# A change to a kernel

A Trainium2 kernel in raw Bass. Each change is traced through the code before it is run; then its result is given, and at the end why.

## The inputs

The reference program's inputs, by name, type and shape:

~~~text
x: float32 [2, 512, 128]
ctx_1024: float32 [2, 32, 128]
mask_BxS2_ik0: int32 [2, 32]
L0_xattn_Wq: float32 [128, 128]
L0_xattn_bq: float32 [128]
L0_xattn_Wk: float32 [128, 128]
L0_xattn_bk: float32 [128]
L0_xattn_Wv: float32 [128, 128]
L0_xattn_bv: float32 [128]
L0_xattn_Wo: float32 [128, 128]
L0_xattn_bo: float32 [128]
L0_ffn_shared_w1: float32 [512, 128]
L0_ffn_shared_b1: float32 [512]
L0_ffn_shared_w2: float32 [128, 512]
L0_ffn_shared_b2: float32 [128]
L0_ffn_router_w: float32 [8, 128]
L0_ffn_router_b: float32 [8]
L0_ffn_spec_w1: float32 [8, 512, 128]
L0_ffn_spec_b1: float32 [8, 512]
L0_ffn_spec_w2: float32 [8, 128, 512]
L0_ffn_spec_b2: float32 [8, 128]
~~~

## The kernel

This version passes the check below. Parts that the changes do not touch are left out, as marked.

~~~python
from contextlib import ExitStack
import concourse.bass as bass
from concourse import mybir
ALU = mybir.AluOpType
ACT = mybir.ActivationFunctionType
F32 = mybir.dt.float32
F32R = mybir.dt.float32r
I32 = mybir.dt.int32
U32 = mybir.dt.uint32
AX_X = mybir.AxisListType.X
P = 128
HEADS, HD = 16, 8
NEG = -1e30
EPS = 1e-5
# ... lines 15 to 20 stand in the diff
    HK = HEADS * KEYS
    T = S // P
    NT = B * T
    NE = experts.shape[0]
    R = NE - 1
    F = experts.shape[2] // 2
    FC = F // P
    HC = HK // P
    HG = P // KEYS
    VC = HG * (HD + 1)
    SCALE = float(HD) ** -0.5
    C_CTX4 = C_CTX + B * KEYS
    C_BQ = C_CTX4 + B * P
    C_BK = C_BQ + 1
    C_WR = C_BQ + 2
# ... lines 36 to 39 left out
    assert params.shape[1] == C_B2 + NE and S == 512 and D == P and HK == 512
    assert B == 2 and HALF % 2 == 1 and (LAST - HALF - 1) % 2 == 0
    combt_dram = nc.dram_tensor("combt_scratch", [R, B, S], F32, kind="Internal").ap()
    def slot(e):
        return e % 2 if e else 2
    with ExitStack() as ctx:
# ... lines 46 to 49 left out
        par = sb("par", [P, C_B2 + NE])
        rowb = sb("rowb", [P, rows.shape[1]])
        maskb = sb("maskb", [P, B * KEYS], I32)
        ident = sb("ident", [P, P])
        headmask = sb("headmask", [P, HEADS, KEYS])
# ... lines 55 to 57 left out
        xin = sb("xin", [P, B, T, P])
        xb = sb("xb", [P, B, T, P])
        x2 = sb("x2", [P, B, T, P])
        xn = sb("xn", [P, B, T, P])
        stats = sb("stats", [P, T, 6])
        mv = sb("mv", [P, 2, B, T, 2])
        vareps = sb("vareps", [P, 2, B, T])
        rstd = sb("rstd", [P, 2, B, T])
        xt0 = sb("xt0", [P, B, T * P])
        q_hi = sb("q_hi", [P, B, T * P], F32R)
        q_lo = sb("q_lo", [P, B, T * P], F32R)
# ... lines 69 to 71 left out
        kbd_hi = sb("kbd_hi", [P, B, HEADS, KEYS], F32R)
        kbd_lo = sb("kbd_lo", [P, B, HEADS, KEYS], F32R)
# ... lines 74 to 80 left out
        rowmax = sb("rowmax", [P, 2, HEADS])
        probs = sb("probs", [P, T, HK])
        probt = sb("probt", [P, 2, HK])
        rrow = sb("rrow", [P, 2, HEADS])
        on = sb("on", [P, 2, P])
        ont = sb("ont", [P, 2, P])
        xt_hi = sb("xt_hi", [P, B, T * P], F32R)
        xt_lo = sb("xt_lo", [P, B, T * P], F32R)
# ... lines 89 to 101 left out
        combb = sb("combb", [P, 2, B, S])
# ... lines 103 to 106 left out
        h_full = sb("h_full", [P, FC, B * S])
        h_hi = sb("h_hi", [P, FC, B * S], F32R)
        h_lo = sb("h_lo", [P, FC, B * S], F32R)
        scaled = sb("scaled", [P, B, S])
        acc = sb("acc", [P, B, S])
        fin = sb("fin", [P, B, T, P])
        ps = [ctx.enter_context(nc.psum_tensor(f"ps{i}", [P, 1024], F32)) for i in range(4)]
        def bank(i):
            return ps[i // 2][:, 512 * (i % 2):512 * (i % 2) + 512]
# ... lines 116 to 122 stand in the diff
            sem("params_in"), sem("biases_in"), sem("rows_in"), sem("mask_in"))
        x_in = [sem(f"x_in{b}") for b in range(B)]
        ident_ready, headmask_ready, groupmask_ready, neghalf_ready, iota_ready, ones_ready = (
            sem("ident_ready"), sem("headmask_ready"), sem("groupmask_ready"), sem("neghalf_ready"),
            sem("iota_ready"), sem("ones_ready"))
# ... lines 128 to 133 left out
        st_done = [sem(f"ln{k}_stats") for k in range(2)]
        mv_done = [sem(f"ln{k}_meanvar") for k in range(2)]
# ... lines 136 to 138 left out
        tr_done = [sem(f"ln{k}_transposed") for k in range(2)]
        xt0_done, q_psum, qhi_done, qlo_done = sem("xt0_done"), sem("q_psum"), sem("qhi_done"), sem("qlo_done")
        xhi_done, xlo_done = sem("xhi_done"), sem("xlo_done")
        scores_done, max_done, shift_done, exp_done = (
            sem("scores_done"), sem("max_done"), sem("shift_done"), sem("exp_done"))
        ptr_done, probt_done, o_done, recip_done, on_done, ot_done, ont_done, y_done, x2_done = (
            sem("ptr_done"), sem("probt_done"), sem("o_done"), sem("recip_done"), sem("on_done"),
            sem("ot_done"), sem("ont_done"), sem("y_done"), sem("x2_done"))
# ... lines 147 to 151 left out
        combt_psum, combt_ready = sem("combt_psum"), sem("combt_ready")
# ... lines 153 to 155 left out
        w_in = [sem(f"w_in{s}") for s in range(3)]
        whi_done = [sem(f"w{n + 1}hi_done") for n in range(2)]
        wlo_done = [sem(f"w{n + 1}lo_done") for n in range(2)]
        b1_ready = sem("b1_ready")
        up_done, gelu_done, hhi_done, hlo_done, down_done = (
# ... lines 161 to 166 stand in the diff
            return 2 * (HALF - 1) + 2 * (e - HALF) + b + 1
        HALVES = [(e, b) for b in range(B) for e in range(HALF)]
        SCALED = {(e, b): b * (HALF - 1) + e for e, b in HALVES}
        block = ctx.enter_context(nc.Block())
        @block.sync
        def _(sp):
            sp.dma_start(xin[:, 0], x[0].rearrange("(p t) d -> p t d", t=T)).then_inc(x_in[0], 16)
            sp.dma_start(xin[:, 1], x[1].rearrange("(p t) d -> p t d", t=T)).then_inc(x_in[1], 16)
            def load_weights(e, s):
                sp.dma_start(wst[:, s], experts[e]).then_inc(w_in[s], 16)
            def load_comb(e, s):
                sp.dma_start(combb[:, s], combt_dram[e - 1].partition_broadcast(P)).then_inc(comb_in[s], 16)
            for e in range(HALF):
# ... lines 180 to 195 stand in the diff
                e = i * 2 + HALF
                for j in range(2):
                    sp.wait_ge(wlo_done[1], e + j + 1)
                    load_weights(e + j + 2, 1 - j)
                    sp.wait_ge(scaled_done, scaled_after(e + j - 1, 1))
                    load_comb(e + j + 1, j)
            sp.wait_ge(scaled_done, scaled_after(LAST - 2, 1))
            load_comb(LAST, 0)
            for b in range(B):
                sp.wait_ge(fin_done, b + 1)
                sp.dma_start(out[b].rearrange("(p t) d -> p t d", t=T), fin[:, b]).then_inc(out_stored, 16)
            sp.wait_ge(out_stored, 16 * B)
        @block.gpsimd
        def _(pool):
            pool.memset(ident[:], 0.0).then_inc(ident_ready, 1)
# ... lines 211 to 218 left out
            pool.affine_select(out=ident[:], in_=ident[:], compare_op=ALU.not_equal, fill=1.0, base=0,
                               pattern=[[-1, P]], channel_multiplier=1).then_inc(ident_ready, 1)
            keep(headmask[:], headmask_ready, 1, 0, [[-HD, HEADS], [0, KEYS]], 1)
            keep(headmask[:], headmask_ready, 2, HD - 1, [[HD, HEADS], [0, KEYS]], -1)
# ... lines 223 to 229 left out
            def block_k(b):
                for part, source in ((kbd_hi, k_hi), (kbd_lo, k_lo)):
                    pool.tensor_tensor(part[:, b], headmask[:],
                                       source[:, b * KEYS:(b + 1) * KEYS].unsqueeze(1)
                                       .broadcast_to([P, HEADS, KEYS]), ALU.mult).then_inc(kbd_ready, 1)
            def mask_row(b):
                pool.tensor_scalar(maskrow[:, b].rearrange("p (h k) -> p h k", h=HEADS),
                                   isvalid[0:1, b * KEYS:(b + 1) * KEYS].unsqueeze(1)
                                   .broadcast_to([1, HEADS, KEYS]),
                                   -NEG, NEG, ALU.mult, ALU.add).then_inc(maskrow_ready, 1)
            def add_bo(b):
                pool.wait_ge(rows_in, 16)
                pool.wait_ge(x_in[b], 16)
                pool.tensor_tensor(xb[:, b], xin[:, b],
                                   rowb[:, R_BO:R_BO + P].unsqueeze(1).broadcast_to([P, T, P]),
                                   ALU.add).then_inc(xb_ready, 1)
            def split_w_lo(e, s, n):
                part = slice(n * F, (n + 1) * F)
                pool.wait_ge(whi_done[n], e + 1)
                pool.tensor_tensor(w_lo[s][:, part], wst[:, s, part], w_hi[s][:, part].bitcast(F32),
                                   ALU.subtract).then_inc(wlo_done[n], 1)
            def accumulate(b, n, before):
# ... lines 252 to 254 left out
                pool.tensor_tensor(acc[:, b], acc[:, b], scaled[:, b], ALU.add).then_inc(acc_done, 1)
# ... lines 256 to 266 left out
            split_w_lo(0, slot(0), 0)
            add_bo(1)
            split_w_lo(1, slot(1), 0)
            rstd_of(1, 0)
            split_w_lo(2, slot(2), 0)
            rstd_of(1, 1)
# ... lines 273 to 286 stand in the diff
                    split_w_lo(e + j + 2, 1 - j, 0)
                    split_w_lo(e + j + 1, j, 1)
                    for b in range(B):
                        accumulate(b, scaled_after(e + j, b), scaled_after(e + j - 1, b))
            split_w_lo(LAST, 0, 1)
            for e in (LAST - 1, LAST):
                for b in range(B):
                    accumulate(b, scaled_after(e, b), scaled_after(e - 1, b))
        @block.scalar
        def _(act):
# ... lines 297 to 308 stand in the diff
                act.activation(probs[:, i % T], probs[:, i % T], ACT.Exp).then_inc(exp_done, 1)
            def copy_probt(i):
                act.wait_ge(ptr_done, i + 1)
                if i >= 2:
                    act.wait_ge(o_done, i - 1)
                act.activation(probt[:, i % 2], bank(TB), ACT.Copy).then_inc(probt_done, 1)
            def copy_ont(i):
# ... lines 316 to 325 stand in the diff
            def copy_combt(b):
                act.wait_ge(combt_psum, b + 1)
                act.activation(combt[:, b], bank(TB)[0:R], ACT.Copy).then_inc(combt_ready, 1)
            def gelu_half(u, f):
                e, b = HALVES[u]
                src = bank(f % 2)
# ... lines 332 to 344 stand in the diff
                act.activation(b1cur[:, s], par[:, bass.ds(C_B1 + e * FC, FC)], ACT.Copy).then_inc(b1_ready, 1)
            def gelu(e, s, f):
                src = ps[f % 2][:]
# ... lines 348 to 375 stand in the diff
                        copy_combt(0)
                    if (u, f) == (1, 3):
                        xt_high(1)
                    if (u, f) == (2, 1):
                        router_tanh(1)
                    if (u, f) == (3, 1):
                        copy_combt(1)
            take_b1(HALF, 1)
            for f in range(FC):
                gelu(HALF, 1, f)
            take_b1(HALF + 1, 0)
            with act.Fori(0, (LAST - HALF - 1) // 2) as i:
                e = i * 2 + HALF
                for j in range(2):
                    for f in range(FC):
                        gelu(e + j + 1, j, f)
                    take_b1(e + j + 2, 1 - j)
            for f in range(FC):
                gelu(LAST, 0, f)
# ... lines 395 to 406 stand in the diff
                dve.wait_ge(rs_done[k], b + 1)
                for t in range(T):
                    dve.tensor_scalar(xn[:, b, t], src[:, b, t], mv[:, k, b, t, 0:1], rstd[:, k, b, t:t + 1],
# ... lines 410 to 420 stand in the diff
                dve.tensor_reduce(rowmax[:, i % 2], sc, AX_X, ALU.max).then_inc(max_done, 1)
                dve.wait_ge(max_done, i + 1)
                if i >= T:
                    dve.wait_ge(ptr_done, i - T + 1)
                dve.tensor_tensor(heads(probs[:, i % T]), sc,
# ... lines 426 to 432 stand in the diff
                if i >= 2:
                    dve.wait_ge(ot_done, i - 1)
                dve.tensor_tensor(on[:, i % 2].rearrange("p (h d) -> p h d", h=HEADS), o[:, :, 0:HD],
                                  rrow[:, i % 2].unsqueeze(2).broadcast_to([P, HEADS, HD]),
                                  ALU.mult).then_inc(on_done, 1)
# ... lines 438 to 448 stand in the diff
                if isinstance(e, int) and e < HALF:
                    dve.wait_ge(w_in[s], 16)
                else:
                    dve.wait_ge(w_in[s], e * 8 + (8 if s == 1 else 0))
                    dve.wait_ge((up_done, down_done)[n], FC * (e + 2))
                dve.tensor_copy(w_hi[s][:, part], wst[:, s, part]).then_inc(whi_done[n], 1)
            def route_top(b):
                dve.wait_ge(logit_psum, b + 1)
                lg = bank(TB)[:, 0:2 * T * R].rearrange("p (t e) -> p t e", t=T)
                dve.tensor_tensor(loghi[:, b], lg[:, :, 0:R],
                                  rowb[:, R_BR:R_BR + R].unsqueeze(1).broadcast_to([P, T, R]),
                                  ALU.add).then_inc(loghi_ready, 1)
                dve.wait_ge(loghi_ready, b + 1)
                dve.tensor_tensor(logits[:, b], lg[:, :, R:2 * R], loghi[:, b], ALU.add).then_inc(logit_ready, 1)
                dve.wait_ge(logit_ready, b + 1)
                for t in range(T):
                    dve.max(top8[:, b, t], logits[:, b, t]).then_inc(top_ready, 1)
                dve.wait_ge(top_ready, T * (b + 1))
                dve.tensor_tensor(gap[:, b], top8[:, b, :, 1], top8[:, b, :, 0], ALU.subtract).then_inc(gap_ready, 1)
                for t in range(T):
                    dve.max_index(idx8[:, b, t], top8[:, b, t], logits[:, b, t]).then_inc(idx_ready, 1)
            def route_weights(b):
                dve.wait_ge(idx_ready, T * (b + 1))
                dve.tensor_copy(idxf[:, b], idx8[:, b, :, 0:2]).then_inc(idxf_ready, 1)
                dve.wait_ge(tanh_ready, b + 1)
                for n, sign in enumerate((-0.5, 0.5)):
                    dve.tensor_scalar(w12[:, b, :, n], tanhgap[:, b], sign, 0.5, ALU.mult,
                                      ALU.add).then_inc(w12_ready, 1)
                dve.wait_ge(idxf_ready, b + 1)
                dve.tensor_tensor(hot[:, b],
                                  iota8[:].unsqueeze(1).unsqueeze(1).broadcast_to([P, T, 2, R]),
                                  idxf[:, b].unsqueeze(3).broadcast_to([P, T, 2, R]),
                                  ALU.is_equal).then_inc(hot_ready, 1)
                dve.wait_ge(w12_ready, 2 * (b + 1))
                dve.wait_ge(hot_ready, b + 1)
                dve.tensor_tensor(hotw[:, b], hot[:, b], w12[:, b].unsqueeze(3).broadcast_to([P, T, 2, R]),
                                  ALU.mult).then_inc(hotw_ready, 1)
# ... lines 486 to 492 stand in the diff
            dve.wait_ge(k_ready, 1)
            dve.tensor_copy(k_hi[:].bitcast(F32R), k_full[:]).then_inc(khi_ready, 1)
            dve.wait_ge(khi_ready, 1)
# ... lines 496 to 502 stand in the diff
            dve.tensor_reduce(anyvalid[:], isvalid[:].rearrange("p (b k) -> p b k", b=B), AX_X,
# ... lines 504 to 509 stand in the diff
                dve.tensor_tensor(vb[:, b], bank(MB[0])[:, b * P:(b + 1) * P], rowb[:, R_BV:R_BV + P],
                                  ALU.add).then_inc(vb_ready, 1)
            dve.wait_ge(groupmask_ready, 3)
            dve.wait_ge(any_ready, 1)
            for b in range(B):
# ... lines 515 to 520 left out
            dve.wait_ge(groupany_ready, B)
            for b in range(B):
                for c in range(HC):
                    dve.tensor_tensor(vaug[:, b, c, :, 0:HD],
# ... lines 525 to 561 stand in the diff
            def start_sum(b, u):
                dve.wait_ge(down_done, FC * (u + 1))
                dve.tensor_scalar(acc[:, b], bank(DB[u]), par[:, C_B2:C_B2 + 1], None,
                                  ALU.add).then_inc(acc_init, 1)
            def weigh_half(u):
                e, b = HALVES[u]
                dve.wait_ge(down_done, FC * (u + 1))
                dve.wait_ge(half_comb_in[e, b], 16)
                if e > 1:
                    dve.wait_ge(acc_done, SCALED[e, b] - 1)
                dve.scalar_tensor_tensor(out=scaled[:, b], in0=bank(DB[u]), scalar=par[:, C_B2 + e:C_B2 + e + 1],
                                         in1=combb[:, e % 2, b], op0=ALU.add, op1=ALU.mult).then_inc(scaled_done, 1)
# ... lines 574 to 598 stand in the diff
                b2 = par[:, bass.ds(C_B2 + e, 1)]
                dve.wait_ge(down_done, FC * (unit(e) + 1))
                dve.wait_ge(comb_in[s], e * 8 - (8 if s == 1 else 16))
                for b in range(B):
# ... lines 603 to 611 stand in the diff
                e = i * 2 + HALF
                for j in range(2):
                    h_low(e + j + 1, 0)
                    split_w_hi(e + j + 2, 1 - j, 0)
                    split_w_hi(e + j + 1, j, 1)
                    for f in range(1, FC):
                        h_low(e + j + 1, f)
                    weigh(e + j, 1 - j)
            h_low(LAST, 0)
            split_w_hi(LAST, 0, 1)
            for f in range(1, FC):
                h_low(LAST, f)
            weigh(LAST - 1, 1)
            weigh(LAST, 0)
            for b in range(B):
                dve.wait_ge(back_done, b + 1)
                dve.tensor_tensor(fin[:, b].rearrange("p t d -> p (t d)"), bank(b),
                                  x2[:, b].rearrange("p t d -> p (t d)"), ALU.add).then_inc(fin_done, 1)
# ... lines 630 to 648 stand in the diff
                    pe.wait_ge(shift_done, i - 1)
                qh, ql = (a[:, b, t * P:(t + 1) * P] for a in (q_hi, q_lo))
                kh, kl = (a[:, b].rearrange("p h k -> p (h k)") for a in (kbd_hi, kbd_lo))
                o = bank(SB[i % 2])
# ... lines 653 to 656 left out
            def transpose_probs(i):
                pe.wait_ge(exp_done, i + 1)
                if i >= 1:
                    pe.wait_ge(probt_done, i)
                for c in range(HC):
                    mm = pe.transpose(bank(TB)[:, c * P:(c + 1) * P], probs[:, i % T, c * P:(c + 1) * P], ident[:])
# ... lines 663 to 685 stand in the diff
                    mm = pe.matmul(o, xt_hi[:, b, t * P:(t + 1) * P], wr2[:], start=False, stop=True)
                mm.then_inc(logit_psum, 1)
            def transpose_comb(b):
                pe.wait_ge(comb_ready, b + 1)
                for t in range(T):
                    mm = pe.transpose(bank(TB)[0:R, t * P:(t + 1) * P], comb[:, b, t], ident[:])
                mm.then_inc(combt_psum, 1)
            def up_half(u, f):
                e, b = HALVES[u]
                if f == 0:
# ... lines 696 to 705 stand in the diff
                pe.matmul(bank(f % 2), wh, xt_hi[:, b], start=False, stop=True).then_inc(up_done, 1)
            def down_half(u, f):
# ... lines 708 to 719 stand in the diff
                        pe.wait_ge(acc_init, B)
# ... lines 721 to 733 stand in the diff
                              stop=last).then_inc(down_done, 1)
# ... lines 735 to 741 stand in the diff
                    pe.matmul(o, wl, xt_hi[:, b], start=True, stop=False)
                    pe.matmul(o, wh, xt_lo[:, b], start=False, stop=False)
                    mm = pe.matmul(o, wh, xt_hi[:, b], start=False, stop=True)
                mm.then_inc(up_done, 1)
            def down(e, s, f):
# ... lines 747 to 753 stand in the diff
                    hh, hl = (h[:, f, b * S:(b + 1) * S] for h in (h_hi, h_lo))
                    pe.matmul(o, wl, hh, start=(f == 0), stop=False)
                    pe.matmul(o, wh, hl, start=False, stop=False)
                    mm = pe.matmul(o, wh, hh, start=False, stop=(f == FC - 1))
                mm.then_inc(down_done, 1)
            pe.wait_ge(params_in, 16)
            pe.matmul(bank(MB[1])[:, 0:B * KEYS], par[:, C_WK:C_WK + P],
                      par[:, C_CTX:C_CTX + B * KEYS], start=True, stop=True).then_inc(k_psum, 1)
            for b in range(B):
                mm = pe.matmul(bank(MB[0])[:, b * P:(b + 1) * P], par[:, C_CTX4 + b * P:C_CTX4 + (b + 1) * P],
                               par[:, C_WV:C_WV + P], start=True, stop=True)
# ... lines 765 to 777 stand in the diff
                if 3 <= s < NT + 3:
                    project_out(s - 3)
                if 1 <= s <= NT:
                    attend(s - 1)
                if 2 <= s < NT + 2:
                    transpose_on(s - 2)
                if s < NT:
                    transpose_probs(s)
            for s in range(T + 4):
                attention_step(s)
            transpose_norm(1, 0)
# ... lines 789 to 797 stand in the diff
            for u in range(1, 2 * HALF):
# ... lines 799 to 808 stand in the diff
                    up_half(u, f)
# ... lines 810 to 816 stand in the diff
                e = i * 2 + HALF
                for j in range(2):
                    for f in range(FC):
                        up(e + j + 1, j, f)
# ... lines 821 to 826 left out
            for b in range(B):
                pe.wait_ge(acc_done, scaled_after(LAST, b))
                for t in range(T):
                    mm = pe.transpose(bank(b)[:, t * P:(t + 1) * P], acc[:, b, t * P:(t + 1) * P], ident[:])
                mm.then_inc(back_done, 1)
# ... lines 832 to 871 left out
~~~

## The check

Each version is built for the chip and then run in the instruction-level simulator with its race detector on. The run must end, and the outputs must be finite and agree with the reference within bounds. A version can fail by a data race, a semaphore race, a deadlock, NaN or inf, wrong values, a read of memory that it has not written, or a refusal by the build. The simulator fills memory that was never written with NaN and refuses most reads of bytes that still belong to an earlier tile. The race detector takes semaphore waits and drains, with what follows from them, as order. Queue order serves between TensorE's matmuls and transposes, except in the row-tile case below; on another engine it does not order a compute instruction's write after an earlier compute instruction's read, whatever the distance. It also counts as data races, when nothing orders them, two engines on one PSUM bank and 32-partition quadrant, reads included; two matmuls from different row tiles of one tiling mode into one bank and quadrant; and two Pool instructions in which different Q7 cores both read or both write the same 16 partitions, the cores being counted from each operand's start partition. A wait on an engine's compute instruction covers its earlier compute instructions. Most reads of SBUF or PSUM bytes last written under another tensor's name are refused, padding included.

## Change 1, to the kernel above

~~~diff
--- before.py
+++ after.py
@@ -15,6 +15,7 @@
 C_WK, C_WV, C_WQ, C_WO = 0, P, 2 * P, 3 * P
 C_CTX = 4 * P
 HALF = 3
+PLAIN = 1
 def xattn_moe_kernel(nc, x, params, rows, mask, experts, out):
     B, S, D = x.shape
     KEYS = mask.shape[1] // B
@@ -116,7 +117,8 @@
         QB = (1, 2)
         SB = (3, 4)
         TB = 5
-        MB = (6, 7)
+        NB = (0, 4)
+        MB = (6, 7, 2)
         O_, OT_, Y_ = slice(0, HC * VC), slice(256, 384), slice(384, 512)
         DB = (2, 2, 2, 4, 5, 4)
         params_in, biases_in, rows_in, mask_in = (
@@ -161,6 +163,7 @@
             sem("up_done"), sem("gelu_done"), sem("hhi_done"), sem("hlo_done"), sem("down_done"))
         acc_init, scaled_done, acc_done = sem("acc_init"), sem("scaled_done"), sem("acc_done")
         back_done, fin_done, out_stored = sem("back_done"), sem("fin_done"), sem("out_stored")
+        HALVE = (slice(0, S // 2), slice(S // 2, S))
         def unit(e):
             return e + HALF
         def scaled_after(e, b):
@@ -180,16 +183,18 @@
                 load_weights(e, slot(e))
             sp.dma_start(par[:, C_B1:C_B2 + NE], params[:, C_B1:C_B2 + NE]).then_inc(biases_in, 16)
             for b in range(B):
+                if b == 1:
+                    for e in (HALF, HALF + 1):
+                        sp.wait_ge(wlo_done[1], e - 1)
+                        if PLAIN > e - 2:
+                            sp.wait_ge(down_done, FC * (e - 1))
+                        load_weights(e, e % 2)
                 sp.wait_ge(combt_ready, b + 1)
                 sp.dma_start(combt_dram[:, b], combt[:, b]).then_inc(combt_stored[b], 16)
                 sp.wait_ge(combt_stored[b], 16)
                 for e in range(1, HALF):
                     sp.dma_start(combb[:, e % 2, b],
                                  combt_dram[e - 1, b:b + 1].partition_broadcast(P)).then_inc(half_comb_in[e, b], 16)
-            for e in (HALF, HALF + 1):
-                sp.wait_ge(wlo_done[1], e - 1)
-                sp.wait_ge(down_done, FC * (e - 1))
-                load_weights(e, e % 2)
             sp.wait_ge(scaled_done, SCALED[HALF - 2, 1])
             load_comb(HALF, 1)
             with sp.Fori(0, (LAST - HALF - 1) // 2) as i:
@@ -273,14 +278,15 @@
             for e in range(HALF):
                 split_w_lo(e, slot(e), 1)
             for e, b in HALVES:
+                if (e, b) == (HALF - 2, B - 1):
+                    split_w_lo(HALF, 1, 0)
                 if e == 1:
                     pool.wait_ge(acc_init, b + 1)
                 if e:
                     accumulate(b, SCALED[e, b], SCALED[e, b] - 1 if e > 1 else None)
                 if (e, b) == (HALF - 2, B - 1):
-                    split_w_lo(HALF, 1, 0)
+                    split_w_lo(HALF, 1, 1)
                     split_w_lo(HALF + 1, 0, 0)
-                    split_w_lo(HALF, 1, 1)
             with pool.Fori(0, (LAST - HALF - 1) // 2) as i:
                 e = i * 2 + HALF
                 for j in range(2):
@@ -297,12 +303,12 @@
             act.dma_start(par[:, 0:C_B1], params[:, 0:C_B1]).then_inc(params_in, 16)
             act.dma_start(rowb[:], rows.partition_broadcast(P)).then_inc(rows_in, 16)
             act.dma_start(maskb[:], mask.partition_broadcast(P)).then_inc(mask_in, 16)
-            def copy_xt0(b):
-                act.wait_ge(tr_done[0], b + 1)
-                act.activation(xt0[:, b], bank(TB), ACT.Copy).then_inc(xt0_done, 1)
-            def q_high(b):
-                act.wait_ge(q_psum, b + 1)
-                act.activation(q_hi[:, b], bank(QB[b]), ACT.Identity,
+            def copy_xt0(b, h):
+                act.wait_ge(tr_done[0], 2 * b + h + 1)
+                act.activation(xt0[:, b, HALVE[h]], bank(TB)[:, HALVE[h]], ACT.Copy).then_inc(xt0_done, 1)
+            def q_high(b, h):
+                act.wait_ge(q_psum, 2 * b + h + 1)
+                act.activation(q_hi[:, b, HALVE[h]], bank(QB[b])[:, HALVE[h]], ACT.Identity,
                                bias=par[:, C_BQ:C_BQ + 1]).then_inc(qhi_done, 1)
             def exp(i):
                 act.wait_ge(shift_done, i + 1)
@@ -316,10 +322,10 @@
                 act.wait_ge(ot_done, i + 1)
                 if i >= 2:
                     act.wait_ge(y_done, i - 1)
-                act.activation(ont[:, i % 2], bank(MB[i % 2])[:, OT_], ACT.Copy).then_inc(ont_done, 1)
+                act.activation(ont[:, i % 2], bank(MB[i % 3])[:, OT_], ACT.Copy).then_inc(ont_done, 1)
             def xt_high(b):
-                act.wait_ge(tr_done[1], b + 1)
-                act.activation(xt_hi[:, b], bank(TB), ACT.Copy).then_inc(xhi_done, 1)
+                act.wait_ge(tr_done[1], 2 * (b + 1))
+                act.activation(xt_hi[:, b], bank(NB[b]), ACT.Copy).then_inc(xhi_done, 1)
             def router_tanh(b):
                 act.wait_ge(gap_ready, b + 1)
                 act.activation(tanhgap[:, b], gap[:, b], ACT.Tanh, scale=0.5).then_inc(tanh_ready, 1)
@@ -332,13 +338,13 @@
                 b1 = par[:, C_B1 + e * FC + f:C_B1 + e * FC + f + 1]
                 dst = slice(b * S, (b + 1) * S)
                 act.wait_ge(up_done, FC * u + f + 1)
-                if 0 < u < HALF:
+                if 0 < u <= PLAIN:
                     act.wait_ge(down_done, FC * (u - 1) + f + 1)
-                if u > HALF:
-                    act.wait_ge(hlo_done, FC * (u - 1 - HALF) + f + 1)
+                if u > PLAIN:
+                    act.wait_ge(hlo_done, FC * (u - 1 - PLAIN) + f + 1)
                 act.activation(h_full[:, f, dst], src, ACT.Gelu_apprx_tanh, bias=b1).then_inc(gelu_done, 1)
-                if u >= HALF:
-                    if u > HALF:
+                if u >= PLAIN:
+                    if u > PLAIN:
                         act.wait_ge(down_done, FC * (u - 1) + f + 1)
                     act.activation(h_hi[:, f, dst], src, ACT.Gelu_apprx_tanh, bias=b1).then_inc(hhi_done, 1)
             def take_b1(e, s):
@@ -348,28 +354,35 @@
                 b1 = b1cur[:, s, f:f + 1]
                 act.wait_ge(b1_ready, e - HALF + 1)
                 act.wait_ge(up_done, FC * unit(e) + f + 1)
-                act.wait_ge(hlo_done, FC * (e - 1) + f + 1)
+                act.wait_ge(hlo_done, FC * (unit(e) - 1 - PLAIN) + f + 1)
                 act.activation(h_full[:, f], src, ACT.Gelu_apprx_tanh, bias=b1).then_inc(gelu_done, 1)
                 act.wait_ge(down_done, FC * (unit(e) - 1) + f + 1)
                 act.activation(h_hi[:, f], src, ACT.Gelu_apprx_tanh, bias=b1).then_inc(hhi_done, 1)
-            copy_xt0(0)
-            q_high(0)
-            copy_xt0(1)
-            for s in range(NT + 3):
-                if s >= 3:
+            copy_xt0(0, 0)
+            copy_xt0(0, 1)
+            q_high(0, 0)
+            q_high(0, 1)
+            copy_xt0(1, 0)
+            copy_xt0(1, 1)
+            def attention_step(s):
+                if 3 <= s < NT + 3:
                     copy_ont(s - 3)
                 if 1 <= s <= NT:
                     copy_probt(s - 1)
                 if s < NT:
                     exp(s)
+            for s in range(T + 5):
+                attention_step(s)
                 if s == 1:
-                    q_high(1)
-                if s == T + 4:
-                    xt_high(0)
-                    act.wait_ge(biases_in, 16)
+                    q_high(1, 0)
+                    q_high(1, 1)
+            xt_high(0)
+            act.wait_ge(biases_in, 16)
             for u in range(2 * HALF):
                 for f in range(FC):
                     gelu_half(u, f)
+                    if u == 0 and f < 2:
+                        attention_step(T + 5 + f)
                     if (u, f) == (0, 1):
                         router_tanh(0)
                     if (u, f) == (0, 3):
@@ -395,12 +408,12 @@
         @block.vector
         def _(dve):
             dve.memset(ones_r[:].bitcast(F32), 1.0).then_inc(ones_ready, 1)
-            def meanvar(k, b, src):
-                for t in range(T):
-                    dve.bn_stats(stats[:, t], src[:, b, t]).then_inc(st_done[k], 1)
-                for t in range(T):
-                    dve.wait_ge(st_done[k], T * b + t + 1)
-                    dve.bn_aggr(mv[:, k, b, t], stats[:, t]).then_inc(mv_done[k], 1)
+            def tile_stats(k, b, t, src):
+                dve.bn_stats(stats[:, t], src[:, b, t]).then_inc(st_done[k], 1)
+            def tile_meanvar(k, b, t):
+                dve.wait_ge(st_done[k], T * b + t + 1)
+                dve.bn_aggr(mv[:, k, b, t], stats[:, t]).then_inc(mv_done[k], 1)
+            def var_eps(k, b):
                 dve.wait_ge(mv_done[k], T * (b + 1))
                 dve.tensor_scalar(vareps[:, k, b], mv[:, k, b, :, 1], EPS, None, ALU.add).then_inc(ve_done[k], 1)
             def norm(k, b, src):
@@ -410,11 +423,11 @@
                                       ALU.subtract, ALU.mult).then_inc(xn_done[k], 1)
             def heads(ap):
                 return ap.rearrange("p (h k) -> p h k", h=HEADS)
-            def q_low(b):
-                dve.wait_ge(qhi_done, b + 1)
-                dve.scalar_tensor_tensor(out=q_lo[:, b], in0=bank(QB[b]), scalar=par[:, C_BQ:C_BQ + 1],
-                                         in1=q_hi[:, b].bitcast(F32), op0=ALU.add,
-                                         op1=ALU.subtract).then_inc(qlo_done, 1)
+            def q_low(b, h):
+                dve.wait_ge(qhi_done, 2 * b + h + 1)
+                dve.scalar_tensor_tensor(out=q_lo[:, b, HALVE[h]], in0=bank(QB[b])[:, HALVE[h]],
+                                         scalar=par[:, C_BQ:C_BQ + 1], in1=q_hi[:, b, HALVE[h]].bitcast(F32),
+                                         op0=ALU.add, op1=ALU.subtract).then_inc(qlo_done, 1)
             def shift(i):
                 sc = heads(bank(SB[i % 2]))
                 dve.wait_ge(scores_done, i + 1)
@@ -426,7 +439,7 @@
                                   rowmax[:, i % 2].unsqueeze(2).broadcast_to([P, HEADS, KEYS]),
                                   ALU.subtract).then_inc(shift_done, 1)
             def normalise(i):
-                o = bank(MB[i % 2])[:, O_].rearrange("p (h c) -> p h c", h=HEADS)
+                o = bank(MB[i % 3])[:, O_].rearrange("p (h c) -> p h c", h=HEADS)
                 dve.wait_ge(o_done, i + 1)
                 dve.reciprocal(rrow[:, i % 2], o[:, :, HD]).then_inc(recip_done, 1)
                 dve.wait_ge(recip_done, i + 1)
@@ -438,11 +451,11 @@
             def residual(i):
                 dve.wait_ge(y_done, i + 1)
                 dve.wait_ge(xb_ready, i // T + 1)
-                dve.tensor_tensor(x2[:, i // T, i % T], bank(MB[i % 2])[:, Y_], xb[:, i // T, i % T],
+                dve.tensor_tensor(x2[:, i // T, i % T], bank(MB[i % 3])[:, Y_], xb[:, i // T, i % T],
                                   ALU.add).then_inc(x2_done, 1)
             def xt_low(b):
                 dve.wait_ge(xhi_done, b + 1)
-                dve.tensor_tensor(xt_lo[:, b], bank(TB), xt_hi[:, b].bitcast(F32),
+                dve.tensor_tensor(xt_lo[:, b], bank(NB[b]), xt_hi[:, b].bitcast(F32),
                                   ALU.subtract).then_inc(xlo_done, 1)
             def split_w_hi(e, s, n):
                 part = slice(n * F, (n + 1) * F)
@@ -486,7 +499,11 @@
                 dve.wait_ge(hotw_ready, b + 1)
                 dve.tensor_tensor(comb[:, b], hotw[:, b, :, 0], hotw[:, b, :, 1], ALU.add).then_inc(comb_ready, 1)
             dve.wait_ge(x_in[0], 16)
-            meanvar(0, 0, xin)
+            for t in range(T):
+                tile_stats(0, 0, t, xin)
+            for t in range(T):
+                tile_meanvar(0, 0, t)
+            var_eps(0, 0)
             dve.wait_ge(k_psum, 1)
             dve.tensor_scalar(k_full[:], bank(MB[1])[:, 0:B * KEYS], par[:, C_BK:C_BK + 1], SCALE,
                               ALU.add, ALU.mult).then_inc(k_ready, 1)
@@ -496,7 +513,11 @@
             dve.tensor_tensor(k_lo[:], k_full[:], k_hi[:], ALU.subtract).then_inc(klo_ready, 1)
             norm(0, 0, xin)
             dve.wait_ge(x_in[1], 16)
-            meanvar(0, 1, xin)
+            for t in range(T):
+                tile_stats(0, 1, t, xin)
+            for t in range(T):
+                tile_meanvar(0, 1, t)
+            var_eps(0, 1)
             dve.wait_ge(mask_in, 16)
             dve.tensor_scalar(isvalid[:], maskb[:], 0.0, None, ALU.not_equal).then_inc(valid_ready, 1)
             dve.wait_ge(valid_ready, 1)
@@ -504,6 +525,8 @@
                               ALU.max).then_inc(any_ready, 1)
             split_w_hi(0, slot(0), 0)
             norm(0, 1, xin)
+            q_low(0, 0)
+            q_low(0, 1)
             dve.wait_ge(v_psum, 1)
             dve.wait_ge(rows_in, 16)
             for b in range(B):
@@ -525,37 +548,43 @@
                                       vb[:, b, c * HG * HD:(c + 1) * HG * HD].rearrange("p (h d) -> p h d", h=HG),
                                       groupany[:, b].unsqueeze(2).broadcast_to([P, HG, HD]),
                                       ALU.mult).then_inc(vaug_ready, 1)
-            q_low(0)
             dve.tensor_copy(wr2[:, 0:R], par[:, C_WR:C_WR + R]).then_inc(wr_hi_ready, 1)
             dve.wait_ge(wr_hi_ready, 1)
             dve.tensor_tensor(wr2[:, R:2 * R], par[:, C_WR:C_WR + R], wr2[:, 0:R].bitcast(F32),
                               ALU.subtract).then_inc(wr_ready, 1)
             def attention_step(s):
+                if s >= 4:
+                    b, t = divmod(s - 4, T)
+                    dve.wait_ge(x2_done, s - 3)
+                    tile_stats(1, b, t, x2)
+                    if t == T - 1:
+                        tile_meanvar(1, b, t)
+                        var_eps(1, b)
                 if s < NT:
                     shift(s)
+                if s >= 4 and t < T - 1:
+                    tile_meanvar(1, b, t)
+                if s == T + 3:
+                    norm(1, 0, x2)
                 if 2 <= s < NT + 2:
                     normalise(s - 2)
                 if 3 <= s < NT + 3:
                     residual(s - 3)
-            for s in range(T + 3):
+            for s in range(T + 5):
                 attention_step(s)
                 if s == 1:
-                    q_low(1)
+                    q_low(1, 0)
+                    q_low(1, 1)
                 if s in (2, 3):
                     split_w_hi(s - 1, slot(s - 1), 0)
-                if s > 3:
+                if 3 < s < HALF + 4:
                     split_w_hi(s - 4, slot(s - 4), 1)
-            dve.wait_ge(x2_done, T)
-            meanvar(1, 0, x2)
-            attention_step(T + 3)
-            norm(1, 0, x2)
-            attention_step(T + 4)
-            xt_low(0)
+                if s == T + 4:
+                    xt_low(0)
             attention_step(T + 5)
             route_top(0)
             attention_step(T + 6)
-            dve.wait_ge(x2_done, 2 * T)
-            meanvar(1, 1, x2)
+            attention_step(T + 7)
             route_weights(0)
             norm(1, 1, x2)
             dve.wait_ge(biases_in, 16)
@@ -574,25 +603,27 @@
             def h_low_half(u, f):
                 dst = slice(HALVES[u][1] * S, (HALVES[u][1] + 1) * S)
                 dve.wait_ge(gelu_done, FC * u + f + 1)
-                dve.wait_ge(hhi_done, FC * (u - HALF) + f + 1)
+                dve.wait_ge(hhi_done, FC * (u - PLAIN) + f + 1)
                 dve.tensor_tensor(h_lo[:, f, dst], h_full[:, f, dst], h_hi[:, f, dst].bitcast(F32),
                                   ALU.subtract).then_inc(hlo_done, 1)
-            start_sum(0, 0)
-            xt_low(1)
-            route_top(1)
-            weigh_half(1)
-            route_weights(1)
-            for u in range(HALF, 2 * HALF):
+            for u in range(PLAIN, 2 * HALF):
                 for f in range(FC):
                     h_low_half(u, f)
+                    if (u, f) == (1, 1):
+                        xt_low(1)
+                    if (u, f) == (1, 3):
+                        route_top(1)
+                    if (u, f) == (2, 3):
+                        route_weights(1)
+                    if (u, f) == (2 * HALF - 1, 0):
+                        split_w_hi(HALF, 1, 0)
                 if HALVES[u - 1][0]:
                     weigh_half(u - 1)
                 else:
-                    start_sum(1, u - 1)
-            split_w_hi(HALF, 1, 0)
+                    start_sum(HALVES[u - 1][1], u - 1)
             def h_low(e, f):
                 dve.wait_ge(gelu_done, FC * unit(e) + f + 1)
-                dve.wait_ge(hhi_done, FC * e + f + 1)
+                dve.wait_ge(hhi_done, FC * (unit(e) - PLAIN) + f + 1)
                 dve.tensor_tensor(h_lo[:, f], h_full[:, f], h_hi[:, f].bitcast(F32),
                                   ALU.subtract).then_inc(hlo_done, 1)
             def weigh(e, s):
@@ -603,9 +634,10 @@
                     dve.wait_ge(acc_done, scaled_after(e - 1, b))
                     dve.scalar_tensor_tensor(out=scaled[:, b], in0=ps[2 + s][:, b * S:(b + 1) * S], scalar=b2,
                                              in1=combb[:, s, b], op0=ALU.add, op1=ALU.mult).then_inc(scaled_done, 1)
+            split_w_hi(HALF, 1, 1)
+            h_low(HALF, 0)
             split_w_hi(HALF + 1, 0, 0)
-            split_w_hi(HALF, 1, 1)
-            for f in range(FC):
+            for f in range(1, FC):
                 h_low(HALF, f)
             weigh_half(2 * HALF - 1)
             with dve.Fori(0, (LAST - HALF - 1) // 2) as i:
@@ -630,19 +662,20 @@
         @block.tensor
         def _(pe):
             def transpose_norm(k, b):
-                if b == 0 and k == 1:
-                    pe.wait_ge(probt_done, NT)
                 for t in range(T):
                     pe.wait_ge(xn_done[k], T * b + t + 1)
-                    mm = pe.transpose(bank(TB)[:, t * P:(t + 1) * P], xn[:, b, t], ident[:])
-                mm.then_inc(tr_done[k], 1)
-            def project_q(b):
-                pe.wait_ge(xt0_done, b + 1)
-                pe.matmul(bank(QB[b]), par[:, C_WQ:C_WQ + P], xt0[:, b], start=True, stop=True).then_inc(q_psum, 1)
+                    mm = pe.transpose(bank(NB[b] if k else TB)[:, t * P:(t + 1) * P], xn[:, b, t], ident[:])
+                    if t % 2:
+                        mm.then_inc(tr_done[k], 1)
+            def project_q(b, h):
+                pe.wait_ge(xt0_done, 2 * b + h + 1)
+                pe.matmul(bank(QB[b])[:, HALVE[h]], par[:, C_WQ:C_WQ + P], xt0[:, b, HALVE[h]],
+                          start=True, stop=True).then_inc(q_psum, 1)
             def scores(i):
                 b, t = divmod(i, T)
+                if t % 2 == 0:
+                    pe.wait_ge(qlo_done, 2 * b + t // 2 + 1)
                 if t == 0:
-                    pe.wait_ge(qlo_done, b + 1)
                     pe.wait_ge(kbd_ready, 2 * (b + 1))
                     pe.wait_ge(maskrow_ready, b + 1)
                 if i >= 2:
@@ -663,23 +696,26 @@
                 mm.then_inc(ptr_done, 1)
             def attend(i):
                 pe.wait_ge(probt_done, i + 1)
-                if i < 2:
+                if i == 0:
                     pe.wait_ge(vaug_ready, B + B * HC)
-                else:
-                    pe.wait_ge(x2_done, i - 1)
+                if i == 2:
+                    pe.wait_ge(qlo_done, 2 * B)
+                if i > 2:
+                    pe.wait_ge(x2_done, i - 2)
                 for c in range(HC):
-                    mm = pe.matmul(bank(MB[i % 2])[:, c * VC:(c + 1) * VC], probt[:, i % 2, c * P:(c + 1) * P],
+                    mm = pe.matmul(bank(MB[i % 3])[:, c * VC:(c + 1) * VC], probt[:, i % 2, c * P:(c + 1) * P],
                                    vaug[:, i // T, c].rearrange("p h c -> p (h c)"), start=True, stop=True)
                 mm.then_inc(o_done, 1)
             def transpose_on(i):
                 pe.wait_ge(on_done, i + 1)
-                pe.transpose(bank(MB[i % 2])[:, OT_], on[:, i % 2], ident[:]).then_inc(ot_done, 1)
+                pe.transpose(bank(MB[i % 3])[:, OT_], on[:, i % 2], ident[:]).then_inc(ot_done, 1)
             def project_out(i):
                 pe.wait_ge(ont_done, i + 1)
-                pe.matmul(bank(MB[i % 2])[:, Y_], ont[:, i % 2], par[:, C_WO:C_WO + P],
+                pe.matmul(bank(MB[i % 3])[:, Y_], ont[:, i % 2], par[:, C_WO:C_WO + P],
                           start=True, stop=True).then_inc(y_done, 1)
             def router(b):
                 pe.wait_ge(xlo_done, b + 1)
+                pe.wait_ge(probt_done, NT)
                 for t in range(T):
                     o = bank(TB)[:, t * 2 * R:(t + 1) * 2 * R]
                     pe.matmul(o, xt_lo[:, b, t * P:(t + 1) * P], wr2[:], start=True, stop=False)
@@ -696,10 +732,10 @@
                     pe.wait_ge(wlo_done[0], e + 1)
                     pe.wait_ge(xlo_done, b + 1)
                 n = FC * u + f - 1
-                if n > 0 and n <= FC * HALF:
+                if n > 0 and n <= FC * PLAIN:
                     pe.wait_ge(gelu_done, n)
                 elif n > 0:
-                    pe.wait_ge(hhi_done, n - FC * HALF)
+                    pe.wait_ge(hhi_done, n - FC * PLAIN)
                 wh, wl = (w[slot(e)][:, f * P:(f + 1) * P] for w in (w_hi, w_lo))
                 pe.matmul(bank(f % 2), wl, xt_hi[:, b], start=True, stop=False)
                 pe.matmul(bank(f % 2), wh, xt_lo[:, b], start=False, stop=False)
@@ -708,12 +744,14 @@
                 e, b = HALVES[u]
                 o = bank(DB[u])
                 if f == 0:
+                    if u == 0:
+                        pe.wait_ge(x2_done, NT - 2)
                     if u == 1:
                         pe.wait_ge(acc_init, 1)
                     if u == 2:
                         pe.wait_ge(scaled_done, SCALED[HALVES[1]])
                     if u == 3:
-                        pe.wait_ge(shift_done, NT)
+                        pe.wait_ge(xlo_done, B)
                     if u == 4:
                         pe.wait_ge(combt_ready, B)
                     if u == 5:
@@ -721,13 +759,13 @@
                 w2 = slice(F + f * P, F + (f + 1) * P)
                 dst = slice(b * S, (b + 1) * S)
                 first, last = f == 0, f == FC - 1
-                if u < HALF:
+                if u < PLAIN:
                     pe.wait_ge(gelu_done, FC * u + f + 1)
                     pe.matmul(o, wst[:, slot(e), w2], h_full[:, f, dst], start=first,
                               stop=last).then_inc(down_done, 1)
                 else:
                     pe.wait_ge(wlo_done[1], e + 1)
-                    pe.wait_ge(hlo_done, FC * (u - HALF) + f + 1)
+                    pe.wait_ge(hlo_done, FC * (u - PLAIN) + f + 1)
                     pe.matmul(o, w_lo[slot(e)][:, w2], h_hi[:, f, dst], start=first, stop=False)
                     pe.matmul(o, w_hi[slot(e)][:, w2], h_lo[:, f, dst], start=False, stop=False)
                     pe.matmul(o, w_hi[slot(e)][:, w2], h_hi[:, f, dst], start=False,
@@ -735,7 +773,7 @@
             def up(e, s, f):
                 if f == 0:
                     pe.wait_ge(wlo_done[0], e + 1)
-                pe.wait_ge(hhi_done, FC * e + (f - 1))
+                pe.wait_ge(hhi_done, FC * (unit(e) - PLAIN) + (f - 1))
                 wh, wl = (w[s][:, f * P:(f + 1) * P] for w in (w_hi, w_lo))
                 for b in range(B):
                     o = ps[f % 2][:, b * S:(b + 1) * S]
@@ -747,7 +785,7 @@
                 if f == 0:
                     pe.wait_ge(scaled_done, scaled_after(e - 2, 1))
                     pe.wait_ge(wlo_done[1], e + 1)
-                pe.wait_ge(hlo_done, FC * e + f + 1)
+                pe.wait_ge(hlo_done, FC * (unit(e) - PLAIN) + f + 1)
                 wh, wl = (w[s][:, F + f * P:F + (f + 1) * P] for w in (w_hi, w_lo))
                 for b in range(B):
                     o = ps[2 + s][:, b * S:(b + 1) * S]
@@ -765,13 +803,13 @@
             mm.then_inc(v_psum, 1)
             pe.wait_ge(ident_ready, 2)
             transpose_norm(0, 0)
-            project_q(0)
-            pe.wait_ge(xt0_done, 1)
+            project_q(0, 0)
+            project_q(0, 1)
             transpose_norm(0, 1)
             pe.wait_ge(ones_ready, 1)
             scores(0)
-            project_q(1)
-            pe.wait_ge(xt0_done, B)
+            project_q(1, 0)
+            project_q(1, 1)
             def attention_step(s):
                 if s + 1 < NT:
                     scores(s + 1)
@@ -789,9 +827,9 @@
             attention_step(T + 4)
             up_half(0, 0)
             attention_step(T + 5)
+            up_half(0, 1)
             pe.wait_ge(wr_ready, 1)
             router(0)
-            up_half(0, 1)
             attention_step(T + 6)
             up_half(0, 2)
             up_half(0, 3)
@@ -799,10 +837,11 @@
                 for f in range(FC):
                     if (u, f) == (1, 1):
                         transpose_comb(0)
-                    if (u, f) == (1, 3):
-                        pe.wait_ge(combt_ready, 1)
+                    if (u, f) == (1, 2):
+                        pe.wait_ge(shift_done, NT)
                         transpose_norm(1, 1)
                     if (u, f) == (2, 1):
+                        pe.wait_ge(combt_ready, 1)
                         router(1)
                     if (u, f) == (3, 1):
                         transpose_comb(1)
@@ -810,7 +849,7 @@
                     down_half(u - 1, f)
             for f in range(FC):
                 if f == 0:
-                    pe.wait_ge(hhi_done, FC * HALF)
+                    pe.wait_ge(hhi_done, FC * (2 * HALF - PLAIN))
                 up(HALF, 1, f)
                 down_half(2 * HALF - 1, f)
             with pe.Fori(0, (LAST - HALF - 1) // 2) as i:
~~~

### Trace

1. The hunks in order:
 - `PLAIN = 1` is added; `NB = (0, 4)` is new and `MB` grows to `(6, 7, 2)`; `HALVE` gives column halves 0:256 and 256:512.
 - SP loads experts 3 and 4 earlier, inside the `combt` loop.
 - Pool reorders `split_w_lo(HALF, ...)`.
 - ACT: `copy_xt0` and `q_high` go by half; `copy_ont` uses `MB[i % 3]`; `xt_high` reads `NB[b]`; the gelu counts use `PLAIN`; the tail attention steps move between gelus.
 - DVE: `meanvar` is cut into tile pieces; `q_low` goes by half; `xt_low` reads `NB[b]`; the h_low range starts at `PLAIN`; the split order changes.
 - PE: `transpose_norm` increments every second tile; `project_q` goes by half; `scores`, `attend`, `router`, `up_half`, `down_half`, `up` and `down` have new waits; two `xt0_done` waits go.

2. Banks of `attend`. With `i % 3`, tiles 0..7 use banks 6, 7, 2, 6, 7, 2, 6, 7. Tile i follows tile i-3, whose residual raises `x2_done` to i-2, and `pe.wait_ge(x2_done, i - 2)` asks exactly that. Tile 2 takes bank 2, which was QB[1]: `pe.wait_ge(qlo_done, 2 * B)` asks 4, all q_low calls. Within a tile the chain o_done, on_done, ot_done, ont_done, y_done alternates the engines one at a time. Tile 5 is the last in bank 2; `down_half(0, 0)` writes it after `x2_done` 6 (`NT - 2`). Closed.

3. NB banks. Bank 0 takes `transpose_norm(1, 0)`; `up_half(0, 0)` rewrites it after `xlo_done` 1, which follows both readers. Bank 4 was SB[1]; `pe.wait_ge(shift_done, NT)` precedes `transpose_norm(1, 1)`. `xt_high` waits `2 * (b + 1)`, both halves, so the whole bank is quiet when ACT reads it. `down_half(3, 0)` writes bank 4 after `xlo_done` 2. Closed.

4. Bank 5 in the first norm. PE runs
 `pe.wait_ge(xn_done[k], T * b + t + 1)`, then the transpose into `bank(NB[b] if k else TB)[:, t * P:(t + 1) * P]`, with `if t % 2: mm.then_inc(tr_done[k], 1)`.
 For k=0, b=0: t=0 and t=1 write columns 0:256 of bank 5, and `tr_done[0]` becomes 1. ACT's `copy_xt0(0, 0)` waits `2 * b + h + 1` = 1 and then reads `bank(TB)[:, HALVE[0]]`, bank 5 on all 128 partitions. PE goes on to t=2: its only wait is `xn_done[0] >= 3`, raised by DVE's `norm`, which does not depend on ACT. It writes columns 256:384 of the same bank.
 Does anything order the ACT read against the writes of t=2 and t=3? `tr_done` value 1 orders t=1 before the read, not the read before t=2. `xt0_done` is first asked for in `project_q(0, 0)`, after all four transposes. The second increment, value 2, gates only `copy_xt0(0, 1)`. So nothing does. The Trainium skill's PSUM page says that two engines on one bank and quadrant collide even at disjoint columns, and the check counts this as a data race. The old code incremented only after t=3, so its copy met a quiet bank.

5. Bank 1 in the query projection. `project_q(0, 0)` writes columns 0:256 and raises `q_psum` to 1; `q_high(0, 0)` then reads them on ACT. `project_q(0, 1)` waits `xt0_done` 2, raised by `copy_xt0(0, 1)`, which stands before `q_high(0, 0)` in ACT's stream. So PE's write of columns 256:512 and ACT's read of 0:256 of bank 1 are unordered, the same fault.
 A third: `q_low(0, 0)` waits `qhi_done` 1 and reads bank 1 on DVE, while `q_high(0, 1)` reads bank 1 on ACT with only a wait on `q_psum` 2. Reads against reads collide too. Batch 1 repeats only the read against read in bank 2, and its `transpose_norm(0, 1)` repeats step 4.

6. The removed `pe.wait_ge(xt0_done, 1)` before `transpose_norm(0, 1)`: `project_q(0, 1)` has already waited for 2, so both copies of batch 0 are finished. The removed `xt0_done, B` is covered by `project_q(1, 1)`, which waits 4. These removals are harmless.

7. `stats` reuse. `tile_stats(1, b, t, x2)` rewrites a slot that an earlier `bn_aggr` read. The `x2_done` wait of `s - 3` names a residual issued after that aggr on the same engine: at s=8, residual(4), at the end of step 7, follows the aggr of t=3. It also orders the x2 read. Closed.

8. Could a deadlock come sooner? ACT's order copy(0,0), copy(0,1), q_high(0,0), q_high(0,1), copy(1,0) matches PE's transpose_norm(0,0), project_q(0,*), transpose_norm(0,1). `q_low(0, *)` stands after `norm(0, 1)` on DVE and needs only `q_high(0, *)`; `scores(0)` then gets `qlo_done` 1.
 At the tail, PE step 9 needs `ont_done` 7 from ACT step 9, which follows `gelu_half(0, 0)`; that needs `up_done` 1, already issued by `up_half(0, 0)`. `router(0)` needs `probt_done` 8, from ACT step 8. No cycle.

9. Expert counts. SP reloads slot 1 for expert 3 after `wlo_done[1]` 2; raw `wst` is read by PE only for u=0, in slot 2, so the skipped `down_done` wait is sound. `split_w_hi(3, 1, 0)` stands at u=5 on DVE and waits `up_done` FC*5, units 0..4, past the last use of expert 1. Pool's `split_w_lo(3, 1, 0)` now precedes the accumulate of (1, 1), which waits scaled 3 from `weigh_half(4)`, after that split on DVE. No cycle. For u=1, `h_full` waits `down_done` f+1 of unit 0 and `hhi_done` starts from 0, matching `u - PLAIN`.

10. Weighing. The new bank assignments and the `PLAIN` counts hold. The column halves do not: a bank is shared between engines as a whole, and halving the increments opens it to the next engine while the first is still writing or reading. Met first is bank 5, PE's third transpose against ACT's `copy_xt0(0, 0)`; bank 1 follows. The missing order holds on every schedule. The forecast is a data race by PSUM bank conflict.

Verdict before the run: it fails with a data race (chance of passing: 3 in 100).

### Result

The version failed with a data race.

~~~text
PsumBankConflict: PSUM bank conflict (core 0): Activation READ(ps2) and the earlier PE WRITE(ps2) both use PSUM bank 5, partitions 0-31, and nothing orders them: the earlier instruction is PE instruction #7 and engine Activation is only synchronized with PE instructions through #5.
Prior Instruction I-1229 :  PE Matmult wait:S[ln0_normed]>=4 out=[dt.float32@ps2_set+896:[[1024, 128], [1, 128]]] in=[dt.float32@ident_set:[[128, 128], [1, 128]], dt.float32@xn_set+384:[[1024, 128], [1, 128]]] start_tensor_calc=True stop_tensor_calc=True is_transpose=True tile_size=(128, 128) tile_position=(0, 0)  update:S[ln0_transposed]++1
Current Instruction I-282 : ACT Activation wait:S[ln0_transposed]>=1 out=[dt.float32@xt0_set:[[1024, 128], [1, 256]]] in=[dt.float32@ps2_set+512:[[1024, 128], [1, 256]], 0, 1, 0] func=ActivationFunctionType.Copy  update:S[xt0_done]++1
~~~

## Trying a fix

Step 4 found it: PE #7, the t=3 transpose, is unordered with `copy_xt0(0, 0)` in bank 5, as PE is known only through #5. Step 5's bank 1 and 2 faults need whole-bank waits too. Separately, `route_top(1)` blocks `start_sum(0, 0)`, which `down_half(1, 0)` awaits before `router(1)`.

~~~diff
--- before.py
+++ after.py
@@ -305,8 +305,8 @@
             act.dma_start(maskb[:], mask.partition_broadcast(P)).then_inc(mask_in, 16)
             def copy_xt0(b, h):
-                act.wait_ge(tr_done[0], 2 * b + h + 1)
+                act.wait_ge(tr_done[0], 2 * (b + 1))
                 act.activation(xt0[:, b, HALVE[h]], bank(TB)[:, HALVE[h]], ACT.Copy).then_inc(xt0_done, 1)
             def q_high(b, h):
-                act.wait_ge(q_psum, 2 * b + h + 1)
+                act.wait_ge(q_psum, 2 * (b + 1))
                 act.activation(q_hi[:, b, HALVE[h]], bank(QB[b])[:, HALVE[h]], ACT.Identity,
                                bias=par[:, C_BQ:C_BQ + 1]).then_inc(qhi_done, 1)
@@ -425,5 +425,5 @@
                 return ap.rearrange("p (h k) -> p h k", h=HEADS)
             def q_low(b, h):
-                dve.wait_ge(qhi_done, 2 * b + h + 1)
+                dve.wait_ge(qhi_done, 2 * (b + 1))
                 dve.scalar_tensor_tensor(out=q_lo[:, b, HALVE[h]], in0=bank(QB[b])[:, HALVE[h]],
                                          scalar=par[:, C_BQ:C_BQ + 1], in1=q_hi[:, b, HALVE[h]].bitcast(F32),
@@ -612,5 +612,5 @@
                     if (u, f) == (1, 1):
                         xt_low(1)
-                    if (u, f) == (1, 3):
+                    if (u, f) == (2, 0):
                         route_top(1)
                     if (u, f) == (2, 3):
~~~

Each first reader now waits for both halves from the previous engine; PE's half waits on `xt0_done` and `qlo_done` stay. No new cycle follows, since both producers precede the wait. At (2, 0), `route_top(1)` follows `start_sum(0, 0)`, so `down_half(1, 0)` can pass and PE reaches `router(1)`; `router_tanh(1)` still comes later. The remaining risk is a further hidden race in the rearranged tail or in left-out lines. Chance of passing: 77 in 100.

The patched version passed the check.

The run bears out the order in banks 5, 1 and 2 and ends without a deadlock, though no run tested the `route_top(1)` move alone; the patched version was not run on a chip. The patch cures both faults. It gives up the overlap of the first half's reader with the second half's producer; half waits on `xt0_done` and `qlo_done` stay. A PE wait on `xt0_done` before t=2 could instead order bank 5.

## Why change 1 failed

By the check, two engines on one PSUM bank and 32-partition quadrant need an order, even at disjoint columns. The earlier kernel incremented `tr_done` once, after t=3, so the copy met a quiet bank.

A second rule decides the deadlock: an engine's in-order stream must not block on a result whose producer needs a later instruction of that stream. Before the change, `start_sum(0, 0)` stood ahead of `route_top(1)`.

By the Trainium skill's PSUM page, a real overlap on trn2 raises `PSUM_COLLISION` and mostly gives the reader wrong data, disjoint columns included, so the results on a chip can be wrong too (not run).

The trace in hindsight. Step 4 decided it, with the right cause. Step 10's "PE's third transpose" is false for the reported pair: the message names the fourth, t=3. By the code the third is unordered with the copy too. Step 8's "No cycle" holds for the tail it traced, but the trace misses the later cycle through `route_top(1)`. That deadlock was never reached in a run; it is real by the code, and the patched version, which moves the call, ran to its end. Step 5's bank 1 conflicts and the read against read in bank 2 are real by the code, unreported, and absent from the patched version.

To carry over. When a completion increment is split so that a consumer on another engine can start on half of a PSUM bank, check that the producer's later accesses, reads included, go to another bank or quadrant, or are ordered before or after that consumer's. When a consumer's wait is moved earlier in an engine's stream, check what its producer still needs from that engine.
